# Start-up ordering on the tensor and scalar engines: first normalised chunk's transpose, mask rows, extension columns and the layer-0 projection loop

A Trainium2 kernel in raw Bass, reviewed for correctness before it was run.

## The reference

~~~python
import numpy as np
import jax
import jax.numpy as jnp
def _softmax(x, axis=-1):
    return jax.nn.softmax(x, axis=axis)
def _gelu(x):
    return jax.nn.gelu(x, approximate=True)
def _silu(x):
    return jax.nn.silu(x)
def _sigmoid(x):
    return jax.nn.sigmoid(x)
def _layernorm(x, axis=-1, eps=1e-05):
    m = jnp.mean(x, axis=axis, keepdims=True)
    v = jnp.var(x, axis=axis, keepdims=True)
    return (x - m) / jnp.sqrt(v + eps)
def _scatter_add(tgt, idx, src, axis=0):
    return tgt.at[idx].add(src)
def _segment_sum(src, seg, n):
    return jax.ops.segment_sum(src, seg, n)
kernel_name = 'mk_adj_ffn_d2_adj_r2_7a8c9c'
def setup_inputs(seed: int=0):
    np.random.seed(seed)
    _w = jnp.asarray
    def _rec_inputs():
        import jax
        import jax.numpy as jnp
        _gk = jax.random.key(seed)
        x = -0.000929 + 1 * jax.random.normal(jax.random.fold_in(_gk, 1), (2048, 128), jnp.float32)
        _a = jax.random.bernoulli(jax.random.fold_in(_gk, 2), 0.0078125, (2048, 2048))
        _a = jnp.logical_or(_a, jnp.swapaxes(_a, -1, -2))
        _a = jnp.logical_or(_a, jnp.eye(2048, dtype=bool))
        adj = _a.astype(jnp.int32)
        return (x, adj)
    x, adj = _rec_inputs()
    def _L0_gnn_setup():
        import jax, jax.numpy as jnp
        import numpy as np
        N = 2048
        IN_DIM = 128
        OUT_DIM = 128
        H = 4
        D = OUT_DIM // H
        ALPHA = 0.2
        NEG_INF = -9000000000000000.0
        key = jax.random.key(seed)
        k1, k2, k3, k4, k5 = jax.random.split(key, 5)
        h = jax.random.normal(k1, (N, IN_DIM), dtype=jnp.float32)
        adj = jax.random.randint(k2, (N, N), 0, 2, dtype=jnp.int32)
        lim_w = 1.414 * np.sqrt(6.0 / (IN_DIM + H * D))
        W = jax.random.uniform(k3, (H * D, IN_DIM), dtype=jnp.float32, minval=-lim_w, maxval=lim_w)
        b = jnp.zeros((H * D,), dtype=jnp.float32)
        lim_a = 1.414 * np.sqrt(6.0 / (H + 2 * D))
        a = jax.random.uniform(k4, (H, 2 * D), dtype=jnp.float32, minval=-lim_a, maxval=lim_a)
        return {'h': h, 'adj': adj, 'W': W, 'b': b, 'a': a}
    _L0_gnn_all = _L0_gnn_setup()
    _L0_gnn_in = {k: v for k, v in _L0_gnn_all.items() if k in ('W', 'b', 'a')}
    del _L0_gnn_all
    def _L0_ffn_setup():
        import jax, jax.numpy as jnp
        import numpy as np
        B, S, D, H, E, K = (8, 4096, 128, 512, 8, 2)
        key = jax.random.key(seed)
        ks = jax.random.split(key, 7)
        s_in = 1.0 / np.sqrt(D)
        s_hid = 1.0 / np.sqrt(H)
        return {'x': jax.random.normal(ks[0], (B, S, D), dtype=jnp.float32), 'Wg': jax.random.uniform(ks[1], (E, D), jnp.float32, -s_in, s_in), 'bg': jax.random.uniform(ks[2], (E,), jnp.float32, -s_in, s_in), 'W1': jax.random.uniform(ks[3], (E, H, D), jnp.float32, -s_in, s_in), 'b1': jax.random.uniform(ks[4], (E, H), jnp.float32, -s_in, s_in), 'W2': jax.random.uniform(ks[5], (E, D, H), jnp.float32, -s_hid, s_hid), 'b2': jax.random.uniform(ks[6], (E, D), jnp.float32, -s_hid, s_hid)}
    _L0_ffn_all = _L0_ffn_setup()
    _L0_ffn_in = {k: v for k, v in _L0_ffn_all.items() if k in ('Wg', 'bg', 'W1', 'b1', 'W2', 'b2')}
    del _L0_ffn_all
    def _L1_gnn_setup():
        import jax, jax.numpy as jnp
        import numpy as np
        N_HEADS = 4
        key = jax.random.key(seed)
        k1, k2, k3, k4 = jax.random.split(key, 4)
        N, IN, OUT = (2048, 128, 128)
        x = jax.random.normal(k1, (N, IN), dtype=jnp.float32)
        adj = jax.random.randint(k2, (N, N), 0, 2, dtype=jnp.int32)
        W = jax.random.normal(k3, (OUT, IN), dtype=jnp.float32) * 0.05
        d_k = OUT // N_HEADS
        a = jax.random.normal(k4, (2 * d_k, 1), dtype=jnp.float32) * 0.05
        return {'x': x, 'adj': adj, 'W': W, 'a': a}
    _L1_gnn_all = _L1_gnn_setup()
    _L1_gnn_in = {k: v for k, v in _L1_gnn_all.items() if k in ('W', 'a')}
    del _L1_gnn_all
    def _L1_ffn_setup():
        import jax, jax.numpy as jnp
        import numpy as np
        B, T, IN_DIM = (64, 128, 128)
        HID, OUT_DIM = (256, 128)
        N_LAYERS, N_EXPERTS, N_SHARED = (2, 16, 1)
        key = jax.random.key(seed)
        ks = jax.random.split(key, 10)
        s = 0.02
        x = jax.random.normal(ks[0], (B, T, IN_DIM), dtype=jnp.float32)
        route_id = jax.random.randint(ks[1], (B,), 0, N_EXPERTS)
        Wi = jax.random.normal(ks[2], (HID, IN_DIM), dtype=jnp.float32) * s
        bi = jnp.zeros((HID,), dtype=jnp.float32)
        Wr = jax.random.normal(ks[3], (N_LAYERS, N_EXPERTS, HID, HID), dtype=jnp.float32) * s
        br = jax.random.normal(ks[4], (N_LAYERS, N_EXPERTS, HID), dtype=jnp.float32) * s
        Ws = jax.random.normal(ks[5], (N_LAYERS, N_SHARED, HID, HID), dtype=jnp.float32) * s
        bs = jax.random.normal(ks[6], (N_LAYERS, N_SHARED, HID), dtype=jnp.float32) * s
        Wo = jax.random.normal(ks[7], (OUT_DIM, HID), dtype=jnp.float32) * s
        bo = jnp.zeros((OUT_DIM,), dtype=jnp.float32)
        return {'x': x, 'route_id': route_id, 'Wi': Wi, 'bi': bi, 'Wr': Wr, 'br': br, 'Ws': Ws, 'bs': bs, 'Wo': Wo, 'bo': bo}
    _L1_ffn_all = _L1_ffn_setup()
    _L1_ffn_in = {k: v for k, v in _L1_ffn_all.items() if k in ('route_id', 'Wi', 'bi', 'Wr', 'br', 'Ws', 'bs', 'Wo', 'bo')}
    del _L1_ffn_all
    return {'x': x, 'adj': adj, 'L0_gnn_W': _L0_gnn_in['W'], 'L0_gnn_b': _L0_gnn_in['b'], 'L0_gnn_a': _L0_gnn_in['a'], 'L0_ffn_Wg': _L0_ffn_in['Wg'], 'L0_ffn_bg': _L0_ffn_in['bg'], 'L0_ffn_W1': _L0_ffn_in['W1'], 'L0_ffn_b1': _L0_ffn_in['b1'], 'L0_ffn_W2': _L0_ffn_in['W2'], 'L0_ffn_b2': _L0_ffn_in['b2'], 'L1_gnn_W': _L1_gnn_in['W'], 'L1_gnn_a': _L1_gnn_in['a'], 'L1_ffn_route_id': _L1_ffn_in['route_id'], 'L1_ffn_Wi': _L1_ffn_in['Wi'], 'L1_ffn_bi': _L1_ffn_in['bi'], 'L1_ffn_Wr': _L1_ffn_in['Wr'], 'L1_ffn_br': _L1_ffn_in['br'], 'L1_ffn_Ws': _L1_ffn_in['Ws'], 'L1_ffn_bs': _L1_ffn_in['bs'], 'L1_ffn_Wo': _L1_ffn_in['Wo'], 'L1_ffn_bo': _L1_ffn_in['bo']}
def reference(x, adj, L0_gnn_W, L0_gnn_b, L0_gnn_a, L0_ffn_Wg, L0_ffn_bg, L0_ffn_W1, L0_ffn_b1, L0_ffn_W2, L0_ffn_b2, L1_gnn_W, L1_gnn_a, L1_ffn_route_id, L1_ffn_Wi, L1_ffn_bi, L1_ffn_Wr, L1_ffn_br, L1_ffn_Ws, L1_ffn_bs, L1_ffn_Wo, L1_ffn_bo):
    import jax
    import jax.numpy as jnp
    def _L0_gnn_ref(h, adj, W, b, a):
        import jax, jax.numpy as jnp
        import numpy as np
        N = 2048
        IN_DIM = 128
        OUT_DIM = 128
        H = 4
        D = OUT_DIM // H
        ALPHA = 0.2
        NEG_INF = -9000000000000000.0
        Wh = (h @ W.T + b).reshape(N, H, D)
        src = jnp.einsum('nhd,hd->nh', Wh, a[:, :D])
        dst = jnp.einsum('nhd,hd->nh', Wh, a[:, D:])
        e = src[:, None, :] + dst[None, :, :]
        e = jax.nn.leaky_relu(e, negative_slope=ALPHA)
        att = jnp.where(adj[:, :, None] == 1, e, NEG_INF)
        att = jax.nn.softmax(att, axis=1)
        h_prime = jnp.einsum('ijh,jhd->ihd', att, Wh)
        return h_prime.reshape(N, H * D)
    def _L0_ffn_ref(x, Wg, bg, W1, b1, W2, b2):
        import jax, jax.numpy as jnp
        import numpy as np
        B, S, D, H, E, K = (8, 4096, 128, 512, 8, 2)
        gate_scores = jnp.einsum('bsd,ed->bse', x, Wg) + bg
        topk_scores, topk_idx = jax.lax.top_k(gate_scores, K)
        topk_probs = jax.nn.softmax(topk_scores, axis=-1)
        combine = jnp.sum(topk_probs[..., None] * jax.nn.one_hot(topk_idx, E, dtype=x.dtype), axis=-2)
        out = jnp.zeros_like(x)
        for e in range(E):
            h = jax.nn.relu(jnp.einsum('bsd,hd->bsh', x, W1[e]) + b1[e])
            y = jnp.einsum('bsh,dh->bsd', h, W2[e]) + b2[e]
            out = out + combine[..., e:e + 1] * y
        return out
    def _L1_gnn_ref(x, adj, W, a):
        import jax, jax.numpy as jnp
        import numpy as np
        N_HEADS = 4
        H = N_HEADS
        N = x.shape[0]
        Wh = x @ W.T
        d_k = Wh.shape[-1] // H
        Whh = Wh.reshape(N, H, d_k)
        a1 = a[:d_k, 0]
        a2 = a[d_k:, 0]
        s1 = jnp.einsum('nhd,d->nh', Whh, a1)
        s2 = jnp.einsum('nhd,d->nh', Whh, a2)
        z = s1[:, None, :] + s2[None, :, :]
        e = jnp.where(z > 0, z, 0.2 * z).mean(-1)
        attn = jnp.where(adj > 0, e, jnp.float32(-9000000000000000.0))
        attn = jax.nn.softmax(attn, axis=1)
        out = jnp.einsum('ij,jhd->ihd', attn, Whh)
        return out.reshape(N, H * d_k)
    def _L1_ffn_ref(x, route_id, Wi, bi, Wr, br, Ws, bs, Wo, bo):
        import jax, jax.numpy as jnp
        import numpy as np
        B, T, IN_DIM = (64, 128, 128)
        HID, OUT_DIM = (256, 128)
        N_LAYERS, N_EXPERTS, N_SHARED = (2, 16, 1)
        flat = x.reshape(-1, x.shape[-1])
        n_tok = flat.shape[0]
        route = jnp.repeat(route_id, n_tok // route_id.shape[0])
        h = jax.nn.relu(flat @ Wi.T + bi)
        n_layers, n_experts = (Wr.shape[0], Wr.shape[1])
        for l in range(n_layers):
            shared = (jnp.einsum('nd,shd->snh', h, Ws[l]) + bs[l][:, None, :]).mean(axis=0)
            routed = jnp.zeros_like(h)
            for e in range(n_experts):
                ye = h @ Wr[l, e].T + br[l, e]
                routed = routed + jnp.where((route == e)[:, None], ye, 0.0)
            h = jax.nn.relu(shared + routed + h)
        out = h @ Wo.T + bo
        return out.reshape(*x.shape[:-1], out.shape[-1])
    x = x + _L0_gnn_ref(_layernorm(x, axis=-1), adj, L0_gnn_W, L0_gnn_b, L0_gnn_a)
    x = x + _L0_ffn_ref(_layernorm(x, axis=-1)[None], L0_ffn_Wg, L0_ffn_bg, L0_ffn_W1, L0_ffn_b1, L0_ffn_W2, L0_ffn_b2)[0]
    x = x + _L1_gnn_ref(_layernorm(x, axis=-1), adj, L1_gnn_W, L1_gnn_a)
    x = x + _L1_ffn_ref(_layernorm(x, axis=-1)[None], L1_ffn_route_id, L1_ffn_Wi, L1_ffn_bi, L1_ffn_Wr, L1_ffn_br, L1_ffn_Ws, L1_ffn_bs, L1_ffn_Wo, L1_ffn_bo)[0]
    return x
_drawn_inputs = setup_inputs
def setup_inputs(seed=0):
    import zlib
    import numpy as np
    out = dict(_drawn_inputs(seed))
    spreads = {'L0_gnn_b': (0.0, 0.1), 'L1_ffn_bi': (0.0, 0.467), 'L1_ffn_bo': (0.0, 0.1)}
    factors = {'L0_ffn_b1': 4.601,
     'L0_ffn_b2': 3.526,
     'L1_gnn_a': 8.0,
     'L1_ffn_Wr': 3.401,
     'L1_ffn_br': 8.0,
     'L1_ffn_Ws': 3.438,
     'L1_ffn_bs': 8.0}
    for name, (base, spread) in spreads.items():
        noise = np.random.default_rng([zlib.crc32(name.encode()), seed]).standard_normal(out[name].shape)
        drawn = base * np.exp(spread * noise) if base else spread * noise
        out[name] = jnp.asarray(drawn.astype(out[name].dtype))
    for name, factor in factors.items():
        out[name] = (out[name] * factor).astype(out[name].dtype)
    return out
~~~

## The kernel before

This version passed the check below.

Parts that the change does not touch are left out, as marked.

~~~python
from contextlib import ExitStack
import numpy as np
import concourse.bass as bass
from concourse import mybir
ALU = mybir.AluOpType
ACT = mybir.ActivationFunctionType
F32 = mybir.dt.float32
BF16 = mybir.dt.bfloat16
I32 = mybir.dt.int32
AX_X = mybir.AxisListType.X
RMAX = bass.bass_isa.ReduceOp.max
P = 128
N = 2048
T = N // P
CT = 4
C = T // CT
CW = CT * P
H = 4
DH = P // H
V1 = DH + 1
PARTS = 3
VW = PARTS * V1
QT = 4
Q = T // QT
E0 = 8
HC = 4
E1 = 16
HID = 256
KC = HID // P
L = 2
GRP = 32
GT = P // GRP
EPS = 1e-5
SLOPE = 0.2
BIG = 2.0 ** 40
SHIFT = 60.0
LIFT = 15.0
NEG = -3.0e38
XC = P + 2 * H
XM = XC + 1
# ... lines 41 to 66 left out
def gnn_moe_stack(nc, a, out):
    with ExitStack() as ctx:
        def sb(name, shape, dt=F32):
            return ctx.enter_context(nc.sbuf_tensor(name, shape, dt))
        def sem(name):
            return ctx.enter_context(nc.semaphore(name))
# ... lines 73 to 75 left out
        hTc = sb("hTc", [P, CW])
        xn = sb("xn", [P, CT, P])
        odiv = sb("odiv", [P, CT, P])
        sbc = sb("sbc", [P, H, CW])
# ... lines 80 to 86 left out
        uf = maskT[:, :, N - 4 * H * V1:N].bitcast(F32).rearrange("p t (h b v) -> p t h b v", h=H, b=2)
        whx0 = arena[:, 8192:8192 + T * XC].rearrange("p (t k) -> p t k", t=T)
        w1 = arena[:, 8192:10240].rearrange("p (s e f) -> p s e f", s=2, e=2)
        w2 = arena[:, 10240:12288].rearrange("p (s e c d) -> p s e c d", s=2, e=2, c=HC)
# ... lines 91 to 175 left out
        bank = [ctx.enter_context(nc.psum_tensor(f"bank{b}", [P, 512], F32)) for b in range(8)]
# ... lines 177 to 222 left out
        NW = 4 + 2 * H + 2
        NW2 = 6 + 2 * PARTS
        NW1 = 5
        NC = 8
        ROWS = (range(6, 8), range(8, 10), range(10, 13), range(13, T))
        HB = (2, 3, 6, 7)
        BANK3 = 2 * C + C * E0
        BANK5 = C * (E0 // 2 + 1)
        FFN_Y = C * (E0 + 1)
# ... lines 232 to 234 left out
        def split(engine, h, then):
            f = uf[:, :, h, :, :]
            for b in range(2):
                engine.tensor_tensor(uf[:, :, h, b, 0:DH], whx0[:, :, h * DH:(h + 1) * DH],
                                     more(bd[:, :, h, b], DH), ALU.mult)
            then(engine.tensor_copy(uf[:, :, h, :, DH], bd[:, :, h, :]))
# ... lines 241 to 353 left out
                    load_rows(r)
            pool.wait_ge(s_w2, 16 * NW2)
            then(nc.gpsimd.tensor_tensor(brs, brs, bsr, ALU.add))
            for g in range(1, P // GRP):
                then(nc.gpsimd.tensor_scalar(above_g[:, g - 1:g], chan[:, 0:1], float(g * GRP), -1.0, ALU.is_ge,
                                             ALU.mult))
            for g in range(1, PARTS):
                then(nc.gpsimd.tensor_copy(bpart, brs))
                then(nc.gpsimd.tensor_scalar(bpart, bpart, above_g[:, g - 1:g], None, ALU.mult))
                then(nc.gpsimd.tensor_tensor(brs, brs, bpart, ALU.add))
            nc.gpsimd.tensor_copy(bparts[:, :, :].rearrange("e l n -> e (l n)"), brs).then_inc(s_wc, 1)
            then(nc.gpsimd.tensor_scalar(above_g[:, :], above_g[:, :], float(GRP), None, ALU.mult))
            for g in range(1, P // GRP):
                then(nc.gpsimd.tensor_tensor(chan[:, :], chan[:, :], above_g[:, g - 1:g], ALU.add))
            for n in range(FFN_Y):
                c, e = divmod(n, E0 + 1)
                pool.wait_ge(ev["y"], n + 1)
                if e:
                    pool.wait_ge(s_acc, n)
                xi = x[:, c * CT:(c + 1) * CT, :]
                nc.gpsimd.tensor_tensor(xi, xi, ysb[:, e % 3, :].rearrange("p (t d) -> p t d", d=P),
                                        ALU.add).then_inc(s_acc, 1)
                if c == C - 1 and e in (2, 3, 5, E0):
                    g = (2, 3, 5, E0).index(e)
                    tiles = slice(g * CT, (g + 1) * CT)
                    pool.wait_ge(s_exp, 3 + g)
                    nc.gpsimd.tensor_tensor(v1[:, tiles, 0:P], whx1[:, tiles, 0:P],
                                            v1[:, tiles, P:P + 1].to_broadcast([P, CT, P]),
                                            ALU.mult).then_inc(s_u, 1)
            nc.gpsimd.tensor_copy(routef[:, :], route16[:, :]).then_inc(s_pool, 1)
            pool.wait_ge(s_pool, 5)
            nc.gpsimd.tensor_scalar(onehot[:, :], routef[:, :], chan[:, 0:1], None,
                                    ALU.is_equal).then_inc(s_pool, 1)
            pool.wait_ge(s_w1, 16 * NW1)
            for l in range(L):
                for kc in range(KC):
                    d = ws[:, l, kc * HID + kc * P:kc * HID + (kc + 1) * P]
                    nc.gpsimd.tensor_tensor(d, d, ident[:, :], ALU.add).then_inc(s_wc, 1)
            pool.wait_ge(s_pool, 6)
            outv = out.rearrange("(t p) d -> p t d", p=P)
            for c in range(C):
                nc.gpsimd.tensor_copy(ohx.rearrange("e (g i) -> e g i", i=GRP),
                                      more(onehot[:, c * CT * GT:(c + 1) * CT * GT], GRP)).then_inc(s_ohx, 1)
                pool.wait_ge(s_xn, 3 * C + c + 1)
                xi = x[:, c * CT:(c + 1) * CT, :]
                nc.gpsimd.tensor_tensor(xi, xi, bo.unsqueeze(1).to_broadcast([P, CT, P]),
                                        ALU.add).then_inc(s_xb, 1)
                pool.wait_ge(s_xb, C + c + 1)
                for i in range(CT):
                    pool.wait_ge(ev["y"], FFN_Y + c * CT + i + 1)
                    xi = x[:, c * CT + i, :]
                    nc.gpsimd.tensor_tensor(xi, xi, ysb[:, 0, i * P:(i + 1) * P], ALU.add).then_inc(s_acc, 1)
                pool.wait_ge(s_acc, FFN_Y + c * CT + CT)
                pool.dma_start(outv[:, c * CT:(c + 1) * CT, :],
                               x[:, c * CT:(c + 1) * CT, :]).then_inc(s_out, 16)
            pool.wait_ge(s_out, 16 * C)
        @block.tensor
        def _(pe):
            k = Count()
            mm = nc.tensor.matmul
            def use(b, event):
                if b in k.bank:
                    name, v = k.freed(b)
                    pe.wait_ge(ev[name], v)
                k.fill(b, event)
            def ln_transpose(b=6, src=xn):
                pe.wait_ge(s_xn, k.event("xn"))
                use(b, "hTc")
                for i in range(CT):
                    last = nc.tensor.transpose(bank[b][:, i * P:(i + 1) * P], src[:, i, :], ident[:, :])
                last.then_inc(full[b], 1)
            def normalised():
                pe.wait_ge(ev["hTc"], k.at("hTc"))
            def mask_rows(r):
                pe.wait_ge(s_adj[r % 4], 16 * (r // 4 + 1))
                for half in range(2):
                    b = 6 + half
                    use(b, "mask")
                    for j in range(T // 2):
                        jt = half * T // 2 + j
                        last = nc.tensor.transpose(bankb[b][:, j * P:(j + 1) * P],
                                                   adj[:, r % 4, jt * P:(jt + 1) * P], identb[:, :])
                    last.then_inc(full[b], 1)
            def project(s, c):
                pe.wait_ge(ev["hTc"], s * 2 * C + c + 1)
                for i in range(CT):
                    b = 2 + i // 2
                    if i % 2 == 0:
                        use(b, "proj")
                    t = c * CT + i
                    last = mm(bank[b][:, (i % 2) * XM:(i % 2) * XM + XC + s], hT[:, t * P:(t + 1) * P],
                              wxs[s][:, 0:XC + s], start=True, stop=True)
                    if i % 2:
                        last.then_inc(full[b], 1)
            def source_row(h, c):
                b = 6 + h % 2
                use(b, "rows")
                mm(bank[b][:, :], wrep[:, h, :], hT[:, bass.ts(c, CW)], start=True,
                   stop=True).then_inc(full[b], 1)
            def attend(h):
                use(0, "att")
                use(1, "att")
                for q in range(Q):
                    pe.wait_ge(s_ind, k.event("ind"))
                    for j in range(QT):
                        t = q * QT + j
                        for i in range(CT):
                            for b in range(2):
                                o = (i % 2) * 2 * VW + b * VW
                                last = mm(bank[i // 2][:, o:o + VW], ind[:, q, b, j, i * P:(i + 1) * P],
                                          u[:, (t * H + h) * 2 + b, :, :],
                                          start=(t == 0 and i % 2 == 0 and b == 0), stop=(t == T - 1),
                                          skip_group_check=True)
                            if t == T - 1 and i % 2:
                                last.then_inc(full[i // 2], 1)
                    if q < Q - 1:
                        last.then_inc(s_indf, 1)
            def scores():
                ln_transpose()
                normalised()
                use(4, "sc")
                for i in range(CT):
                    o = bank[4][:, i * E0:(i + 1) * E0]
                    mm(o, hTc[:, i * P:(i + 1) * P], wgT[:, :], start=True, stop=False)
                    last = mm(o, ones[0:1, :], bg[:, :], start=False, stop=True)
                last.then_inc(full[4], 1)
            def combine():
                pe.wait_ge(s_comb, k.event("comb"))
                use(6, "combT")
                for i in range(CT):
                    last = nc.tensor.transpose(bank[6][0:E0, i * P:(i + 1) * P], comb[:, i, :], ident[:, :])
                last.then_inc(full[6], 1)
                pe.wait_ge(ev["combT"], k.at("combT"))
                use(5, "y")
                for i in range(CT):
                    last = mm(bank[5][:, i * P:(i + 1) * P], combT[:, i, :], b2[:, :], start=True, stop=True)
                last.then_inc(full[5], 1)
            def first_layer(pair):
                s = pair % 2
                pe.wait_ge(s_wp[s], k.event(f"pair{s}", 32))
                for e in (2 * pair, 2 * pair + 1):
                    for c in range(HC):
                        b = HB[c]
                        use(b, "hid")
                        mm(bank[b][:, :], w1[:, s, e % 2, c * P:(c + 1) * P], hTc[:, :], start=True,
                           stop=True).then_inc(full[b], 1)
            def second_layer(pair):
                s = pair % 2
                for e in (2 * pair, 2 * pair + 1):
                    b = 4 + e % 2
                    use(b, "y")
                    pe.wait_ge(ev["hid"], k.at("hid") - (HC if e % 2 == 0 else 0))
                    for i in range(CT):
                        for c in range(HC):
                            last = mm(bank[b][:, i * P:(i + 1) * P], hid[:, e % 2, c, i * P:(i + 1) * P],
                                      w2[:, s, e % 2, c, :], start=(c == 0), stop=(c == HC - 1))
                    last.then_inc(full[b], 1)
            pe.wait_ge(s_const, NC)
            for r in range(CT):
                mask_rows(r)
            pe.wait_ge(s_w, 16 * NW)
            pe.wait_ge(s_brep, 1)
            use(6, "ext")
            mm(bank[6][:, 0:8], wnat[0], asel[0][:, :], start=True, stop=True)
            mm(bank[6][:, 8:16], wnat[1], asel[1][:, :], start=True, stop=True)
            mm(bank[6][:, 16:24], brep, asel[0][:, :], start=True, stop=True).then_inc(full[6], 1)
            for c in range(C + 1):
                if c < C:
                    ln_transpose((6, 4)[c % 2], (xn, odiv)[c % 2])
                if c:
                    project(0, c - 1)
            pe.wait_ge(s_rep, H)
            for h in range(H):
                source_row(h, 0)
            pe.wait_ge(s_wsq, 1)
            use(6, "bound")
            mm(bank[6][:, 0:2 * H + 1], ones[:, :], wsq[:, :], start=True, stop=True).then_inc(full[6], 1)
            for r in range(CT, CT + 2):
                mask_rows(r)
            for h in range(H):
                pe.wait_ge(s_u, h + 1)
                attend(h)
                source_row(h, 1)
                for r in ROWS[h]:
                    mask_rows(r)
            def chunk0(next_rows):
                scores()
                first_layer(0)
                for h in range(H):
                    attend(h)
                    source_row(h, next_rows)
                    if h:
                        first_layer(h)
                    second_layer(h)
                    if h == 0:
                        combine()
            pe.wait_ge(s_w2, 16 * NW2)
            chunk0(2)
            per = {"att": 8, "ind": 16, "rows": 4, "xn": 1, "hTc": 1, "sc": 1, "comb": 1, "combT": 1,
                   "hid": 32, "y": 9, "pair0": 64, "pair1": 64}
            with pe.Fori(2, C) as c:
                k.enter(c, 2, per)
                chunk0((c + 1) % C)
                k.leave(C - 2, per)
            def attend1(t, prob=prob, ready=s_prob):
                if t == 0:
                    use(0, "att")
                    use(1, "att")
                pe.wait_ge(ready, k.event("prob0" if ready is s_prob0 else "prob"))
                for i in range(CT):
                    b, o = (0, i * (P + 1)) if i < 3 else (1, 0)
                    last = mm(bank[b][:, o:o + P + 1], prob[:, t % 8, i * P:(i + 1) * P], v1[:, t, :],
                              start=(t == 0 and i in (0, 3)), stop=(t == T - 1), skip_group_check=True)
                    if t == T - 1 and i >= 2:
                        last.then_inc(full[b], 1)
                if t % QT == QT - 1 and t < T - 1:
                    last.then_inc(s_probf, 1)
            def ready(b):
                name, v = k.freed(b)
                pe.wait_ge(ev[name], v)
            def hidden(i):
                b = 2 + i % 2 * 2
                use(b, "htt")
                for m in range(KC):
                    last = mm(bank[b][:, m * P:(m + 1) * P], wiT[:, m * P:(m + 1) * P],
                              hTc[:, i * P:(i + 1) * P], start=True, stop=True)
                last.then_inc(full[b], 1)
            def layer(i, l):
                r, b = i % 2, 3 + i % 2 * 2
                o = bank[b][:, 0:HID]
                use(b, "htt")
                mm(o, ohx[:, i * P:(i + 1) * P], bparts[:, l, :], start=True, stop=False, skip_group_check=True)
                ready(b - 1)
                for kc in range(KC):
                    mm(o, htt[:, r, l, kc * P:(kc + 1) * P], ws[:, l, kc * HID:(kc + 1) * HID],
                       start=False, stop=False, skip_group_check=True)
                for g in range(GT):
                    s = (r * L + l) * GT + g
                    pe.wait_ge(s_sel[s], k.event(f"sel{r}{l}{g}", 16))
                    for kc in range(KC):
                        c = kc * P + g * GRP
                        last = mm(bank[b][g * GRP:(g + 1) * GRP, 0:HID], htt[:, r, l, c:c + GRP],
                                  wsel[:, s, kc, :], start=False, stop=(kc == KC - 1),
                                  skip_group_check=True, tile_position=(0, g * GRP))
                last.then_inc(full[b], 1)
            def turn(i):
                b = 2 + i % 2 * 2
                ready(b + 1)
                use(b, "htt")
                for kc in range(KC):
                    last = nc.tensor.transpose(bank[b][:, kc * P:(kc + 1) * P],
                                               hn[:, i % 2, kc * P:(kc + 1) * P], ident[:, :])
                last.then_inc(full[b], 1)
            def output(i):
                r, b = i % 2, 3 + i % 2 * 2
                ready(b - 1)
                use(b, "y")
                for kc in range(KC):
                    last = mm(bank[b][:, 0:P], htt[:, r, L, kc * P:(kc + 1) * P], woT[:, kc, :],
                              start=(kc == 0), stop=(kc == KC - 1))
                last.then_inc(full[b], 1)
            def prepare1(c):
                ln_transpose()
                project(1, c)
                if c == 0:
                    pe.wait_ge(s_rep, 2 * H)
                if c < 2:
                    for h in range(H):
                        source_row(h, c)
            def quad(q):
                pe.wait_ge(s_u, H + 1 + q)
                for t in range(q * QT, (q + 1) * QT):
                    attend1(t, prob0, s_prob0)
            scores()
            for h in range(H):
                if h == 3:
                    quad(0)
                first_layer(h)
                if h in (1, 2):
                    prepare1(h)
                second_layer(h)
                if h == 0:
                    combine()
                    prepare1(0)
            quad(1)
            prepare1(3)
            for q in range(2, Q):
                quad(q)
            pe.wait_ge(s_wc, 1 + L * KC)
            def chunk1(next_rows):
                for t in range(QT):
                    attend1(t)
                ln_transpose()
                normalised()
                pe.wait_ge(s_ohx, k.event("ohx"))
                hidden(0)
                for i in range(CT):
                    for l in range(L):
                        layer(i, l)
                        attend1(QT + 3 * i + 2 * l)
                        if i == 0 and l == 0:
                            for h in range(H):
                                source_row(h, next_rows)
                        turn(i)
                        if l == 0:
                            attend1(QT + 3 * i + 1)
                    if i < CT - 1:
                        hidden(i + 1)
                    output(i)
            chunk1(2)
            per = {"att": 2, "prob": 16, "rows": 4, "xn": 1, "hTc": 1, "ohx": 1, "htt": 20, "y": 4}
            per.update({f"sel{r}{l}{g}": 32 for r in range(2) for l in range(L) for g in range(GT)})
            with pe.Fori(2, C) as c:
                k.enter(c, 2, per)
                chunk1((c + 1) % C)
                k.leave(C - 2, per)
            ln_transpose()
            normalised()
            pe.wait_ge(s_ohx, k.event("ohx"))
            for i in range(0, CT, 2):
                pair = (i, i + 1)
                for j in pair:
                    hidden(j)
                for l in range(L):
                    for j in pair:
                        layer(j, l)
                    for j in pair:
                        turn(j)
                for j in pair:
                    output(j)
        @block.scalar
        def _(act):
            k = Count()
            af = nc.scalar.activation
            def got(b):
                act.wait_ge(full[b], k.event(f"full{b}"))
            def ln_out(c=None, b=6):
                got(b)
                af(hTc[:, :] if c is None else hT[:, c * CW:(c + 1) * CW], bank[b][:, :],
                   ACT.Copy).then_inc(ev["hTc"], 1)
            def mask_rows(r):
                for half in range(2):
                    b = 6 + half
                    got(b)
                    af(maskT[:, half * 8:(half + 1) * 8, r * P:(r + 1) * P],
                       bankb[b].rearrange("p (j i) -> p j i", i=P), ACT.Copy).then_inc(ev["mask"], 1)
            def project(whx, c):
                for half in range(2):
                    b = 2 + half
                    got(b)
                    n = whx.shape[2]
                    af(whx[:, c * CT + 2 * half:c * CT + 2 * half + 2, :],
                       bank[b][:, 0:2 * XM].rearrange("p (t k) -> p t k", t=2)[:, :, 0:n],
                       ACT.Copy).then_inc(ev["proj"], 1)
            def source_row(h):
                got(6 + h % 2)
                af(sbc[:, h, :], bank[6 + h % 2][:, :], ACT.Copy).then_inc(ev["rows"], 1)
            def source_rows1(parity):
                for h in range(H):
                    got(6 + h % 2)
                    af(rows1[:, bass.ds((parity * H + h) * CW, CW)], bank[6 + h % 2][:, :], ACT.Exp,
                       bias=nmx[:, h:h + 1], scale=SLOPE).then_inc(ev["rows"], 1)
            def sums(*widths):
                v = k.event("sums") - 1
                if not (isinstance(v, int) and v <= 0):
                    act.wait_ge(s_attf, v)
                o = 0
                for b, w in enumerate(widths):
                    got(b)
                    af(att[:, o:o + w], bank[b][:, 0:w], ACT.Copy).then_inc(ev["att"], 1)
                    o += w
            def y_slot(slots):
                v = k.event("y") - slots
                if not (isinstance(v, int) and v <= 0):
                    act.wait_ge(s_acc, v)
            def scores():
                ln_out()
                got(4)
                af(sc[:, :, :], bank[4][:, 0:CT * E0].rearrange("p (t e) -> p t e", e=E0),
                   ACT.Copy).then_inc(ev["sc"], 1)
            def gate():
                act.wait_ge(s_gap, k.event("gap"))
                af(gst[:, 3, :], gst[:, 2, :], ACT.Exp).then_inc(s_gex, 1)
            def combine():
                got(6)
                af(combT[:, :, :], bank[6][0:E0, :].rearrange("p (t i) -> p t i", i=P),
                   ACT.Copy).then_inc(ev["combT"], 1)
                y_slot(3)
                got(5)
                af(ysb[:, 2, :], bank[5][:, :], ACT.Copy).then_inc(ev["y"], 1)
            def first_layer(pair):
                for e in (2 * pair, 2 * pair + 1):
                    for c in range(HC):
                        got(HB[c])
                        af(hid[:, e % 2, c, :], bank[HB[c]][:, :], ACT.Relu,
                           bias=b1[:, e, c:c + 1]).then_inc(ev["hid"], 1)
            def second_layer(e):
                if e == 0:
                    act.wait_ge(s_comb, k.event("comb"))
                y_slot(3)
                got(4 + e % 2)
                for i in range(CT):
                    last = af(ysb[:, (e if e < 2 else e + 1) % 3, i * P:(i + 1) * P],
                              bank[4 + e % 2][:, i * P:(i + 1) * P], ACT.Copy, scale=comb[:, i, e:e + 1])
                last.then_inc(ev["y"], 1)
            for r in range(CT):
                mask_rows(r)
            got(6)
            af(wxs[0][:, P:XC], bank[6][:, 0:8], ACT.Copy)
            af(wxs[1][:, P:XC], bank[6][:, 8:16], ACT.Copy)
            af(bac[:, :], bank[6][:, 16:24], ACT.Copy).then_inc(ev["ext"], 1)
            for c in range(C + 1):
                if c < C:
                    ln_out(c, (6, 4)[c % 2])
                if c:
                    project(whx0, c - 1)
            for h in range(H):
                source_row(h)
            got(6)
            af(wnorm[:, :], bank[6][:, 0:2 * H + 1], ACT.Copy).then_inc(ev["bound"], 1)
            act.wait_ge(s_arg, 1)
            af(bd[:, :, :, 0], dsh[:, :, :], ACT.Exp, bias=consts[:, 0:1])
            af(bd[:, :, :, 1], dsh[:, :, :], ACT.Exp, bias=consts[:, 1:2], scale=SLOPE).then_inc(s_exp, 1)
            act.wait_ge(s_arg, 2)
            af(ab[:, :, :, 0], arg[:, :, :, 0], ACT.Exp, bias=consts[:, 2:3])
            af(ab[:, :, :, 1], arg[:, :, :, 1], ACT.Exp, bias=consts[:, 3:4]).then_inc(s_exp, 1)
            def above(n, h, q):
                if isinstance(n, int) and n == 0:
                    pass
                elif q < Q - 1:
                    act.wait_ge(s_indf, n * (Q - 1) + (q + 1 - (Q - 1)))
                else:
                    act.wait_ge(full[1], n)
                for j in range(QT):
                    last = af(ind[:, q, 1, j, :], sbc[:, h, :], ACT.Relu, bias=nd[:, q * QT + j, h:h + 1],
                              scale=BIG)
                last.then_inc(s_above, 1)
            def head(c, h):
                above(c * H + h + 1, (h + 1) % H, 1)
                sums(4 * VW, 4 * VW)
                source_row(h)
            for q in range(1, Q):
                above(0, 0, q)
                if q < 3:
                    mask_rows(CT + q - 1)
            act.wait_ge(s_xb, C)
            for h in range(H):
                head(0, h)
                if h == 2:
                    act.wait_ge(s_u, H)
                rows = list(ROWS[h])
                for q in (2, 3):
                    for r in rows[q - 2:q - 1]:
                        mask_rows(r)
                    above(h + 1, (h + 1) % H, q)
                for r in rows[2:]:
                    mask_rows(r)
            per = {"sums": 4, "full0": 4, "full1": 4, "full6": 12, "full7": 10, "full4": 5, "gap": 1, "comb": 1,
                   "full5": 5, "y": 9, "full2": 8, "full3": 8}
            act.wait_ge(s_w2, 16 * NW2)
            act.wait_ge(s_wc, 1)
            def chunk0(c):
                scores()
                first_layer(0)
                gate()
                for h in range(H):
                    head(c, h)
                    if h:
                        first_layer(h)
                    for e in (2 * h, 2 * h + 1):
                        above(c * H + h + 1, (h + 1) % H, 2 + e % 2)
                        second_layer(e)
                    if h == 0:
                        combine()
            chunk0(1)
            with act.Fori(2, C) as c:
                k.enter(c, 2, per)
                chunk0(c)
                k.leave(C - 2, per)
            def prepare1(c):
                tiles = slice(c * CT, (c + 1) * CT)
                ln_out(c)
                project(whx1, c)
                act.wait_ge(ev["proj"], 2 * C + 2 * (c + 1))
                act.wait_ge(s_nmx, 1)
                for h in range(H):
                    af(nd[:, tiles, h], whx1[:, tiles, P + H + h], ACT.Exp, bias=nmx[:, h:h + 1], scale=-SLOPE)
                af(v1[:, tiles, P], whx1[:, tiles, XC], ACT.Exp, bias=nmx[:, H:H + 1]).then_inc(s_exp, 1)
                if c < 2:
                    source_rows1(c)
            scores()
            for h in range(H):
                first_layer(h)
                if h == 0:
                    gate()
                elif h < 3:
                    prepare1(h)
                for e in (2 * h, 2 * h + 1):
                    second_layer(e)
                if h == 0:
                    combine()
                    prepare1(0)
            prepare1(3)
            sums(3 * (P + 1), P + 1)
            def hidden(i):
                b = 2 + i % 2 * 2
                got(b)
                for m in range(KC):
                    last = af(htt[:, i % 2, 0, m * P:(m + 1) * P], bank[b][:, m * P:(m + 1) * P], ACT.Relu,
                              bias=bi[:, m:m + 1])
                last.then_inc(ev["htt"], 1)
            def layer(i):
                b = 3 + i % 2 * 2
                got(b)
                af(hn[:, i % 2, :], bank[b][:, 0:HID], ACT.Relu).then_inc(ev["htt"], 1)
            def turn(i, l):
                b = 2 + i % 2 * 2
                got(b)
                af(htt[:, i % 2, l + 1, :], bank[b][:, 0:HID], ACT.Copy).then_inc(ev["htt"], 1)
            def output(i):
                b = 3 + i % 2 * 2
                y_slot(CT)
                got(b)
                af(ysb[:, 0, i * P:(i + 1) * P], bank[b][:, 0:P], ACT.Copy).then_inc(ev["y"], 1)
            per = {"sums": 1, "full0": 1, "full1": 1, "full6": 3, "full7": 2, "full2": 6, "full3": 6,
                   "full4": 6, "full5": 6, "y": 4}
            with act.Fori(1, C) as c:
                k.enter(c, 1, per)
                ln_out()
                hidden(0)
                for i in range(CT):
                    layer(i)
                    if i == 0:
                        source_rows1((c + 1) % 2)
                    turn(i, 0)
                    layer(i)
                    if i == CT - 1:
                        sums(3 * (P + 1), P + 1)
                    turn(i, 1)
                    if i < CT - 1:
                        hidden(i + 1)
                    output(i)
                k.leave(C - 1, per)
            ln_out()
            for i in range(0, CT, 2):
                pair = (i, i + 1)
                for j in pair:
                    hidden(j)
                for l in range(L):
                    for j in pair:
                        layer(j)
                    for j in pair:
                        turn(j, l)
                for j in pair:
                    output(j)
        @block.vector
        def _(dve):
            k = Count()
            v = nc.vector
            def then(ins):
                ins.then_inc(s_dve, 1)
                dve.wait_ge(s_dve, k.event("dve"))
            def statistics(t0, at=0):
                for i in range(CT):
                    last = v.bn_stats(out=halves[:, at + i, :], in_=x[:, t0 + i, :])
                return last
            def moments_of(n):
                mean = [halves[:, 0:n, 1], halves[:, 0:n, 4]]
                v.tensor_tensor(step[:, 0:n], mean[0], mean[1], ALU.subtract)
                v.tensor_tensor(means[:, 0:n], mean[0], mean[1], ALU.add)
                then(v.tensor_tensor(var[:, 0:n], halves[:, 0:n, 2], halves[:, 0:n, 5], ALU.add))
                v.tensor_scalar(means[:, 0:n], means[:, 0:n], 0.5, None, ALU.mult)
                then(v.tensor_tensor(step[:, 0:n], step[:, 0:n], step[:, 0:n], ALU.mult))
                then(v.scalar_tensor_tensor(var[:, 0:n], step[:, 0:n], P / 4.0, var[:, 0:n], ALU.mult, ALU.add))
            def deviations(n):
                moments_of(n)
                then(v.tensor_scalar(var[:, 0:n], var[:, 0:n], 1.0 / P, EPS, ALU.mult, ALU.add))
                inverse_root(n)
            def scale(t0, to=xn, at=0):
                for i in range(CT):
                    last = v.tensor_scalar(to[:, i, :], x[:, t0 + i, :], means[:, at + i:at + i + 1],
# ... lines 935 to 956 left out
            for c in range(C):
                if c >= 2:
                    dve.wait_ge(ev["hTc"], c - 1)
                scale(c * CT, (xn, odiv)[c % 2], c * CT)
                if c == 0:
                    dve.wait_ge(s_const, NC)
# ... lines 963 to 994 left out
            dve.wait_ge(ev["proj"], 2 * C)
            S0, D0 = whx0[:, :, P:P + H], whx0[:, :, P + H:P + 2 * H]
            then(v.tensor_tensor(nd[:, :, :], D0, bsum[:, :].unsqueeze(1).to_broadcast([P, T, H]), ALU.add))
            then(v.tensor_scalar(thr[:, :, :], nd[:, 0:QT, :], -1.0, None, ALU.mult))
# ... lines 999 to 1148 left out
def kernel(**inputs):
# ... lines 1150 to 1170 left out
    for name, v in lay.items():
        v = np.ascontiguousarray(v)
        arrays[f"in_{name}"] = v
        args[name] = nc.dram_tensor(f"in_{name}", v.shape, mybir.dt.from_np(v.dtype), kind="ExternalInput").ap()
    out = nc.dram_tensor("out_x", (N, P), F32, kind="ExternalOutput").ap()
# ... lines 1176 to 1179 left out
~~~

## The change

The change brings the transpose of the first layer-norm chunk forward. It now sits between the second and third mask row blocks instead of after the extension matmuls. The tensor engine issues `ln_transpose(6, xn)` there and the scalar engine evacuates it with `ln_out(0)` at the matching place, so `hT` chunk 0 is ready early and `xn` is freed sooner for chunk 2. The loop over chunks then starts at 1, and each trip transposes chunk `c` and projects chunk `c - 1`.

~~~diff
--- before.py
+++ after.py
@@ -510,19 +510,20 @@
                     last.then_inc(full[b], 1)
             pe.wait_ge(s_const, NC)
             for r in range(CT):
                 mask_rows(r)
+                if r == 1:
+                    ln_transpose(6, xn)
             pe.wait_ge(s_w, 16 * NW)
             pe.wait_ge(s_brep, 1)
             use(6, "ext")
             mm(bank[6][:, 0:8], wnat[0], asel[0][:, :], start=True, stop=True)
             mm(bank[6][:, 8:16], wnat[1], asel[1][:, :], start=True, stop=True)
             mm(bank[6][:, 16:24], brep, asel[0][:, :], start=True, stop=True).then_inc(full[6], 1)
-            for c in range(C + 1):
+            for c in range(1, C + 1):
                 if c < C:
                     ln_transpose((6, 4)[c % 2], (xn, odiv)[c % 2])
-                if c:
-                    project(0, c - 1)
+                project(0, c - 1)
             pe.wait_ge(s_rep, H)
             for h in range(H):
                 source_row(h, 0)
             pe.wait_ge(s_wsq, 1)
@@ -757,17 +758,18 @@
                               bank[4 + e % 2][:, i * P:(i + 1) * P], ACT.Copy, scale=comb[:, i, e:e + 1])
                 last.then_inc(ev["y"], 1)
             for r in range(CT):
                 mask_rows(r)
+                if r == 1:
+                    ln_out(0)
             got(6)
             af(wxs[0][:, P:XC], bank[6][:, 0:8], ACT.Copy)
             af(wxs[1][:, P:XC], bank[6][:, 8:16], ACT.Copy)
             af(bac[:, :], bank[6][:, 16:24], ACT.Copy).then_inc(ev["ext"], 1)
-            for c in range(C + 1):
+            for c in range(1, C + 1):
                 if c < C:
                     ln_out(c, (6, 4)[c % 2])
-                if c:
-                    project(whx0, c - 1)
+                project(whx0, c - 1)
             for h in range(H):
                 source_row(h)
             got(6)
             af(wnorm[:, :], bank[6][:, 0:2 * H + 1], ACT.Copy).then_inc(ev["bound"], 1)
~~~

## The check

The check is the build for the chip, then a run in the instruction-level simulator with its race detector on. The run must end, and the outputs must be finite and agree with the reference within bounds. The ways it can end:

A. it passes
B. a data race: two accesses to the same memory (SBUF, PSUM or DRAM) that nothing orders, a PSUM bank conflict among them
C. a semaphore race: a wait that different increments can meet, or an increment or clear that is not ordered with a wait and can change what the wait sees
D. deadlock or hang: instructions wait on each other for ever, whether the build finds the cycle, the simulator stops, or the run times out
E. NaN or inf turns up in an output or on the way
F. wrong values: finite, but they differ from the reference by more than the check allows
G. a read of memory that was never written or still holds another tile's data, or an access out of bounds
H. the build refuses the kernel: no space, an operand or instruction that the hardware rules do not allow, or a check of the builder such as low-precision accumulation
I. the chip stops the program with an error

## The review, before the run

**Least trusted place: `project(0, 0)` reading `wxs[0]`.** `project` multiplies by `wxs[s][:, 0:XC + s]`. With s = 0 that is columns 0:136, because XC = 128 + 8. Columns 128:136 are not loaded by DMA. The scalar engine writes them with `af(wxs[0][:, P:XC], bank[6][:, 0:8], ACT.Copy)` and signals two instructions later with `.then_inc(ev["ext"], 1)`.

Before the change, two things ordered that write ahead of the read.
- The chunk-0 `ln_transpose(6, xn)` followed `use(6, "ext")` on the same bank. Its own `use(6, "hTc")` therefore waited for `ev["ext"]` >= 1.
- `project(0, 0)` waits for `ev["hTc"]` >= 1. The scalar engine gave that increment in `ln_out(0)`, after the extension copies in its program order.

After the change, `ln_out(0)` runs after mask row 1, so `ev["hTc"]` reaches 1 before the extension matmuls are even issued.

The tensor engine's waits from the extension matmuls to `project(0, 0)` are now these.
- Chunk 1 waits for `s_xn` >= 2.
- Its `use(4, "hTc")` is the first use of bank 4, so there is no wait.
- `project` waits for `ev["hTc"]` >= 0 + 0 + 1 = 1, which is long met.
- `use(2, "proj")` and `use(3, "proj")` are first uses, so there is no wait.

None of these covers the copy into `wxs[0][:, 128:136]`. The first wait on `ev["ext"]` is now the chunk-2 `use(6, "hTc")`, which comes after `project(0, 0)`. The engines order nothing between themselves without a semaphore (the Trainium skill, "Trainium Architecture — The Big Picture").

The window is real. The extension matmuls may start once `ev["mask"]` reaches 7, which is mask row 3, half 0. The scalar engine still has half 1 to copy, 1024 elements per partition. At the roughly 0.83 ns per element of "ScalarE: Activation LUTs" that is about 1 µs. Only then does it reach the three extension copies. Meanwhile the tensor engine needs only four transposes before it projects. If `s_w` or `s_brep` arrives late, the values may happen to be right, but the accesses remain unordered.

One escape exists. The vector engine could wait for `ev["ext"]` between chunk 0's and chunk 1's `scale`, so that `s_xn` >= 2 would carry the order. The part after `if c == 0: dve.wait_ge(s_const, NC)` is not shown. Such a wait there would stall chunk 1 on the extension round trip, which is unlikely.

**Bank 6 sequence.** Both engines now go mask0, mask1, hTc, mask2, mask3, ext, then chunk 2. The `full[6]` values are 1 to 7 in the same order on both sides. The new `use(6, "hTc")` waits for `ev["mask"]` >= 3, and mask row 2 waits for `ev["hTc"]` >= 1. Safe.

**Bank 7.** Mask row 2, half 1 waits for `ev["mask"]` >= 4, as before. Safe.

**Event totals.** `hTc` still has four increments, in order c = 0..3. `xn`, `mask`, `ext` and `proj` keep their totals, so later loops with `per` start from the same counts. Safe.

**`xn` and `odiv` reuse.** Chunk 2 on the vector engine waits for `ev["hTc"]` >= 1. That still follows the chunk-0 transposes, through `full[6]`. Safe.

**Deadlock.** `scale(0)` comes before the vector engine's wait on `s_const`. From the code shown it needs only `x` and its statistics, so waiting for `s_xn` >= 1 before mask row 2 closes no visible cycle. The x loads and the allocation of `hT` are not shown. A small doubt remains there, for instance an early write of `hT` over staged weights.

**Shapes and numerics.** Operands, dtypes and arithmetic are unchanged. `ident` is covered by `s_const`. If the projection really ran first, it would read never-written columns, which the simulator fills with NaN. The missing order itself is the more direct failure.

Chances: A 9%, B 79%, C 1%, D 3%, E 3%, F 1%, G 3%, H 0.5%, I 0.5%.

Forecast: B

## The result

The version failed with a data race.

~~~text
RaceCondition: Single-core race (core 0)
WRITE(wx0) without proper synchronization with prior op READ(wx0) which is PE instruction #79, but this WRITE is only synchronized with PE instructions through #71.
Prior Instruction I-1100 :  PE Matmult out=[dt.float32@bank3_set+137:[[512, 128], [1, 136]]] in=[dt.float32@wx0_set:[[137, 128], [1, 136]], dt.float32@hT_set+384:[[2048, 128], [1, 128]]] start_tensor_calc=True stop_tensor_calc=True tile_size=(128, 128) tile_position=(0, 0)  update:S[bank3_full]++1
Current Instruction I-5005 : ACT Activation wait:S[bank6_full]>=6 out=[dt.float32@wx0_set+128:[[137, 128], [1, 8]]] in=[dt.float32@bank6_set:[[512, 128], [1, 8]], 0, 1, 0] func=ActivationFunctionType.Copy 
~~~

## The repair

A later version passed the same check. Against the failing version:

~~~diff
--- before.py
+++ after.py
@@ -513,18 +513,19 @@
                 mask_rows(r)
                 if r == 1:
                     ln_transpose(6, xn)
             pe.wait_ge(s_w, 16 * NW)
             pe.wait_ge(s_brep, 1)
             use(6, "ext")
             mm(bank[6][:, 0:8], wnat[0], asel[0][:, :], start=True, stop=True)
             mm(bank[6][:, 8:16], wnat[1], asel[1][:, :], start=True, stop=True)
             mm(bank[6][:, 16:24], brep, asel[0][:, :], start=True, stop=True).then_inc(full[6], 1)
+            pe.wait_ge(ev["ext"], 1)
             for c in range(1, C + 1):
                 if c < C:
                     ln_transpose((6, 4)[c % 2], (xn, odiv)[c % 2])
                 project(0, c - 1)
             pe.wait_ge(s_rep, H)
             for h in range(H):
                 source_row(h, 0)
             pe.wait_ge(s_wsq, 1)
             use(6, "bound")
~~~

## Why

**The fault.** `project(0, 0)` on the tensor engine reads `wxs[0][:, 0:XC + s]`, which is columns 0:136 with s = 0. The scalar engine writes columns 128:136 in `af(wxs[0][:, P:XC], bank[6][:, 0:8], ACT.Copy)`. After the change, no semaphore holds that read back until the write is done.

**How the order was lost.** Before the change, `ln_transpose(6, xn)` for chunk 0 came after the extension matmuls and used the same bank. Its `use(b, "hTc")` therefore had to wait until the scalar engine had freed bank 6 with `.then_inc(ev["ext"], 1)`. In addition, `project` waited for `ev["hTc"]` >= 1, and the scalar engine gave that increment in `ln_out(0)`, after the extension copies in its program.

The change moved both `ln_transpose(6, xn)` and `ln_out(0)` to just after mask row 1. The `ev["hTc"]` count now reaches 1 before the extension matmuls are issued. Chunk 1 transposes into bank 4, and `project(0, 0)` uses banks 2 and 3. All three are first uses, so `use` adds no wait. The next wait on `ev["ext"]` is in chunk 2's `use(6, "hTc")`, after `project(0, 0)`.

**The message, counted out.** The tensor engine's instructions, counted from 1 and leaving out waits, are:
- four mask rows of 16 transposes: #1 to #64, with the four chunk-0 transposes among them, so #68 in all;
- three extension matmuls: #69 to #71;
- four chunk-1 transposes: #72 to #75;
- the four matmuls of `project(0, 0)`: #76 to #79.

So #79 is the matmul with i = 3. This agrees with `hT_set+384` (t = 3), `bank3_set+137` (the second half, offset XM) and the increment of `bank3_full`.

The write waits for `S[bank6_full]>=6`. The fills of bank 6 are mask 0, mask 1, hTc, mask 2, mask 3, ext, so 6 is the third extension matmul, #71. The scalar engine therefore knows of the tensor engine's work only through #71, as the message says. Calling #79 the prior operation means that the simulator had taken the matmul's read before the copy's write. The detector words it as a write after a read. The order the program needs is the reverse.

**The repair.** The only changed line is `pe.wait_ge(ev["ext"], 1)` after the extension matmuls. `ev["ext"]` is incremented by the third copy, into `bac`, which follows the `wxs[0]` copy on the scalar engine. The matmuls of `project(0, 0)` now come after the write. This cures the fault: the projection gets the new columns, and the order no longer depends on timing. The wait closes no cycle, because the scalar engine's waits up to that copy, the last of them `full[6]` >= 6, are all on fills of banks 6 and 7 that the tensor engine has issued by #71.

The early transpose, the early `ln_out(0)` and the loops from 1 all remain in the passing version. They are sound once the order is stated. The wait also delays chunk 1's transposes, which do not read `wxs`. Placing it between `ln_transpose` and `project` at c = 1 should be enough (not run).

**Not settled.** The run stopped at the race, so it does not show which bytes the matmul read or how far the output would have been off.

## On a chip

Yes: a projection that overtakes the copy would use old contents of `wxs[0][:, 128:136]` and put wrong source and destination scores for chunk 0 into `whx0`, with no error raised by anything shown. The Trainium skill's "Trainium Architecture — The Big Picture" says that engines run in parallel and synchronise only through semaphores, and the code has none here. How often the chip's timing would let the matmul win is not shown.

## The review in hindsight

The review named the right pair of accesses, the right letter and the cause. The deciding step was to list every wait between the extension matmuls and `project(0, 0)` and ask what each one proves. It found `ev["hTc"]` >= 1 "long met" and banks 2, 3 and 4 in first use. It then placed the first remaining wait on `ev["ext"]` at chunk 2, "which comes after `project(0, 0)`".

Its count of bank 6, with ext as the sixth fill, is the `S[bank6_full]>=6` of the message. Its remark that the tensor engine "needs only four transposes before it projects" matches the gap from #71 to the first matmul of the projection.

The one escape it left open, a vector-engine wait on `ev["ext"]` ahead of chunk 1's `s_xn`, did not exist or did not order the accesses, as the result shows. That part of the code is left out, so the doubt was fair. No flaw that affects the forecast shows in the reasoning, though its statement that columns 128:136 are not loaded by DMA, and with it the possible NaN, rests on code not shown. No NaN was reported; the run ended at the race.

## What to carry to other kernels

When a step is moved earlier, list what its old waits and increments proved for later code, beyond the buffers it touches itself. Here a wait for a reused PSUM bank, and a counter incremented after another copy, had also ordered an SBUF operand. For each operand of a later matmul, find the semaphore that covers its last writer. If that order was only implied, state it with a wait on the writer's own event.
